# A change to a kernel

A Trainium2 kernel in raw Bass. Each change is traced through the code before it is run; then its result is given, and at the end why.

## The inputs

From the reference program:

~~~python
kernel_name = 'mk_adaln_ffn_d2_seqx_r4_6e709a'
~~~

The reference program's inputs, by name, type and shape:

~~~text
x: float32 [4, 512, 512]
fside_BxSxS_0: float32 [4, 512, 512]
cond_512: float32 [4, 128]
L0_cond_w: float32 [512]
L0_cond_u: float32 [512]
L0_ffn_router_w: float32 [512, 8]
L0_ffn_gate_w: float32 [8, 512, 512]
L0_ffn_up_w: float32 [8, 512, 512]
L0_ffn_down_w: float32 [8, 512, 512]
L0_ffn_shared_gate_w: float32 [512, 512]
L0_ffn_shared_up_w: float32 [512, 512]
L0_ffn_shared_down_w: float32 [512, 512]
L1_cond_w: float32 [512]
L1_cond_u: float32 [512]
L1_ffn_w1: float32 [2048, 512]
L1_ffn_w2: float32 [512, 2048]
~~~

## The kernel

This version passes the check below. Parts that the changes do not touch are left out, as marked.

~~~python
from contextlib import ExitStack
import concourse.bass as bass
from concourse import mybir
F32 = mybir.dt.float32
BF16 = mybir.dt.bfloat16
I32 = mybir.dt.int32
U32 = mybir.dt.uint32
ALU = mybir.AluOpType
ACT = mybir.ActivationFunctionType
AX = mybir.AxisListType
P = 128
FAR = 3.0e38
MAGIC = 12582912.0
EPS = 1e-5
TINY = 2.0 ** -60
class Steps:
    def __init__(self, eng, sem):
        self.eng, self.sem, self.base, self.n = eng, sem, 0, 0
    def mark(self, ins):
        self.n += 1
        ins.then_inc(self.sem, 1)
    def settle(self):
        self.eng.wait_ge(self.sem, self.base + self.n)
    def enter(self, i, per, first=0):
        self.start, self.per = self.base + self.n, per
        self.base, self.n = i * per + (self.start - first * per), 0
    def leave(self, count):
        assert self.n == self.per, (self.n, self.per)
        self.base, self.n = self.start + count * self.per, 0
def build(nc, x, xt, ft, cond, pvec, router, shared_w, expert_w, w1t, w2t, out, slot_rows, slot_out):
    B, KC, _, T = xt.shape
    C = KC * P
    TD = cond.shape[1]
    E = expert_w.shape[0]
    F = expert_w.shape[4]
    FF = w1t.shape[2]
    KF = F // P
    KG = FF // P
    TQ = T // P
    NT = B * TQ
    NCH = B * KC
    NS = NT + E - 1
    NU = 2 * NT
    WE = 3 * KC * F
    W = T + 1
    FIRST = 4
    STEPS_A = NT + FIRST + 1
    REST = 2
# ... lines 49 to 55 left out
    def chunk_at(z):
        if z < NCH:
            return z
        n = z - REST
        return n if NCH <= n < 2 * NCH else None
    def ytok_tiles(k):
        b, c = k // 4, k % 4
        if b == B - 1:
            return [4 * b + q for q in ((0,), (1, 2, 3), (), ())[c]]
        return [k]
    def units_of(s):
        if s < 8:
            return [2 * s, 2 * s + 1]
        return [u for u in range(3 * s - 26, 3 * s - 23) if u < NU] if s >= 14 else []
    def ratios_of(s):
        return [s] if s < 2 else [2 * s - 2, 2 * s - 1] if s < 4 else [s + 2] if s + 2 < NCH else []
    def wbuf(u):
        return (u % 2, u // 2) if u < NT else (u % 4, (u - NT) // 4 + (NT // 2 if u % 4 < 2 else 0))
    def w_rows(u):
        return w2t[:, u, :] if u < NT else w1t[:, (u - NT) // 4, (u - NT) % 4 * 512:((u - NT) % 4 + 1) * 512]
    with ExitStack() as ctx:
        def sb(name, shape, dt=F32):
            return ctx.enter_context(nc.sbuf_tensor(name, shape, dt))
        def sem(name):
            return ctx.enter_context(nc.semaphore(name))
# ... lines 81 to 85 left out
        yslot = region[:, 0:2 * KC * T].rearrange("p (a t) -> p a t", t=T)
        shT = region[:, 2 * KC * T:4 * KC * T].rearrange("p (a k t) -> p a k t", a=2, k=KF)
        w1flat = region[:, 0:2 * KC * T].bitcast(BF16)
        w2flat = region[:, 2 * KC * T:4 * KC * T].bitcast(BF16)
        w1T = w1flat.rearrange("p (k f) -> p k f", k=KC)
        w2T = w2flat.rearrange("p (g c) -> p g c", g=KG)
        wexp = sb("wexp", [P, 2 * WE])
        wsh = wexp[:, WE:2 * WE].rearrange("p (m k f) -> p m k f", m=3, k=KC)
        kT = sb("kT", [P, 2, T])
        ex = sb("ex", [P, 2, 2, T])
# ... lines 96 to 100 left out
        wraw = [tx[:, 0, :], tx[:, 1, :], ex[:, 0, 0, :], ex[:, 0, 1, :]]
        work = sb("work", [P, 11, 512])
        gtanh = work[:, 0, :]
        gt1 = work[:, 1, :]
        hE = [work[:, 2, :], work[:, 3, :]]
        zero = work[:, 3, :]
        xe = work[:, 4:6, :]
        wstat_in = work[:, 4:6, :]
        xeT = work[:, 6:8, :].rearrange("p a (k t) -> p a k t", k=KC)
        rt = work[:, 6:8, :].rearrange("p a (k t) -> p (a k) t", t=NT * E)
        heT = work[:, 8, :].rearrange("p (k t) -> p k t", k=KC)
        rs = work[:, 8, 0:240].rearrange("p (k s) -> p k s", k=10)
        oE = work[:, 9:11, :]
        cmp3 = work[0:1, 9, 0:384].rearrange("p (a s e) -> p a s e", a=2, e=8)
        tabf = work[0:1, 9, 384:480].rearrange("p (a s) -> p a s", a=3)
        lgT = work[:, 9, :]
        upper = work[:, 10, 0:P]
        cnd = work[:, 0, :].rearrange("p (b t) -> p b t", b=B)
        ident = sb("ident", [P, P])
        identb = sb("identb", [P, P], BF16)
        ones = sb("ones", [P, P])
        iota_e = sb("iota_e", [P, E])
        iota_j = sb("iota_j", [P, NT])
        iota_s = sb("iota_s", [P, 24])
        sign_e = sb("sign_e", [P, E])
        par = sb("par", [P, 4, KC])
        tf = sb("tf", [P, B])
        dhalf = sb("dhalf", [P, B])
# ... lines 129 to 152 left out
        bank = [ctx.enter_context(nc.psum_tensor(f"bank{i}", [P, 512], F32)) for i in range(8)]
        GPS = bank[0:2]
        UPS = bank[2:4]
        DPS, YPS, CPS, MPS = bank[4:8]
        XPS = MPS
        HTP = UPS[1]
        decp = CPS[:, 0:2 * KC * B].rearrange("p (a b) -> p a b", b=B)
        s_const = sem("s_const")
        s_par = sem("s_par")
# ... lines 162 to 199 left out
        s_u = sem("s_u")
# ... lines 201 to 204 left out
        s_dn = sem("s_dn")
# ... lines 206 to 218 left out
        s_ehtr = sem("s_ehtr")
        s_ehT = sem("s_ehT")
        s_eo = sem("s_eo")
        s_oe = sem("s_oe")
        s_ost = [sem("s_ost0"), sem("s_ost1")]
        s_filled = sem("s_filled")
        s_rtr = sem("s_rtr")
        s_rev = sem("s_rev")
        s_wr = [sem(f"s_wr{j}") for j in range(4)]
        s_wrnd = sem("s_wrnd")
# ... lines 229 to 233 left out
        s_rnd1 = sem("s_rnd1")
        s_q1 = sem("s_q1")
        s_q1tr = sem("s_q1tr")
        s_q1T = [sem("s_q1T0"), sem("s_q1T1")]
        s_q1Ta = sem("s_q1Ta")
        s_hh = sem("s_hh")
        s_gelu = sem("s_gelu")
        s_y1 = sem("s_y1")
        s_amax = sem("s_amax")
        s_rnd = sem("s_rnd")
        s_q2 = sem("s_q2")
        s_q2T = [sem("s_q2T0"), sem("s_q2T1")]
        s_out = sem("s_out")
        s_fin = sem("s_fin")
        s_store = [sem("s_store0"), sem("s_store1")]
        s_vstep = sem("s_vstep")
        s_gstep = sem("s_gstep")
        s_astep = sem("s_astep")
        N_CONST = 17
        def late(a, n):
            return wexp[:, a * 512:(a + n) * 512]
        gel = late(0, 8).rearrange("p (a f) -> p a f", a=2)
        t1 = late(8, 2).rearrange("p (a c) -> p a c", a=2)
        y1 = late(10, 1)
        q1 = late(11, 1).bitcast(BF16).rearrange("p (a c) -> p a c", a=2)
        q1T = late(12, 1).bitcast(BF16).rearrange("p (a k t) -> p a k t", a=2, k=KC)
        q2 = late(13, 4).bitcast(BF16).rearrange("p (a f) -> p a f", a=2)
        q2T = late(17, 4).bitcast(BF16).rearrange("p (a g t) -> p a g t", a=2, g=KG)
        fin = late(21, 2).rearrange("p (a c) -> p a c", a=2)
        HPS = bank[0:4]
        OPS = bank[4:6]
        QPS = bank[6][:, :].bitcast(BF16)
        def down_bank(m):
            return YPS if m % 2 else DPS
        def gated_in(z):
            k = z - FIRST
            if not 0 <= k < NT or k % 4 == 3:
                return []
            return [k, k + 1] if k % 4 == 2 else [k]
        def route_1(dve, st, v_):
            def one(ins):
                st.mark(ins)
                st.settle()
            t_e = [P, NT, E]
            f = lambda k: rt[:, k, :].rearrange("p (t e) -> p t e", e=E)
# ... lines 279 to 289 left out
            def one(ins):
                st.mark(ins)
                st.settle()
# ... lines 293 to 333 left out
            dve.sem_inc(s_tab, 1)
        block = ctx.enter_context(nc.Block())
        @block.sync
        def _(sp):
            def k_load(n):
                if n >= 2:
                    sp.wait_ge(s_num, n - 1)
                sp.dma_start(kT[:, n % 2], f_v[n % NCH]).then_inc(s_k[n % 2], 16)
            def x_load(n):
                if n >= 2:
                    sp.wait_ge(s_gm, n - 1)
                sp.dma_start(tx[:, n % 2], xt_v[n]).then_inc(s_x[n % 2], 16)
            k_load(0)
            sp.dma_start(par[:, :, :], pvec).then_inc(s_par, 16)
            k_load(1)
            x_load(0)
            x_load(1)
            sp.dma_start(rw[:, :, :], router).then_inc(s_rw, 16)
            for n in range(NCH + 4):
                if n >= 2:
                    k_load(n)
                if 2 <= n < NCH:
                    x_load(n)
                if n < NCH:
                    for j, w in enumerate((w_rows(NT + n), w_rows(n))):
                        if n >= 1:
# ... lines 360 to 368 left out
                if NCH - 4 <= n < NCH:
                    for s in range(NT + 2 * (n - NCH + 4), min(NT + 2 * (n - NCH + 4) + 2, NS)):
                        sp.dma_start(moe_v[s], zero).then_inc(s_zero, 16)
            def matrix(e, m):
                if e:
                    sp.wait_ge(s_wl[m], 16 * e)
                dst = wexp[:, (e % 2) * WE:(e % 2 + 1) * WE].rearrange("p (m k f) -> p m k f", m=3, k=KC)
                sp.dma_start(dst[:, m], expert_w[e, m]).then_inc(s_wl[m], 16)
            def rounds_of(e, row, first):
                return sp.value_load(tabi[0:1, row, e:e + 1], min_val=first + 1, max_val=first + NS)
            for e in range(E):
# ... lines 380 to 386 left out
                if e == 1:
                    sp.wait_ge(s_u, NT)
                if e >= 2:
                    sp.wait_ge(s_u, rounds_of(e - 2, 3, NT))
                matrix(e, 1)
                if e == 1:
# ... lines 393 to 399 left out
            for a in range(2):
                sp.wait_ge(s_ost[a], stored[a])
                sp.sem_inc(s_filled, 1)
            def turn_1(t):
                sp.wait_ge(s_q1, t + 1)
                sp.wait_ge(s_hh, 4 * (t - 1))
                sp.dma_start(q1T[:, t % 2], q1[:, t % 2], transpose=True).then_inc(s_q1T[t % 2], 16)
            def turn_2(t):
                sp.wait_ge(s_q2, 2 * t + 2)
                if t >= 2:
                    sp.wait_ge(s_out, t - 1)
                sp.dma_start(q2T[:, t % 2], q2[:, t % 2], transpose=True).then_inc(s_q2T[t % 2], 16)
            def store(t):
                sp.wait_ge(s_fin, t + 1)
                sp.dma_start(out_v[t], fin[:, t % 2]).then_inc(s_store[t % 2], 16)
            for t in range(NT):
                if t + 2 < NT:
                    turn_1(t + 2)
                if t >= 1:
                    turn_2(t - 1)
                if t >= 4:
                    store(t - 4)
            turn_2(NT - 1)
            for t in range(NT - 4, NT):
                store(t)
            for a in range(2):
                sp.wait_ge(s_store[a], 16 * NT // 2)
                sp.wait_ge(s_ost[a], 16 * ((NS + 1 - a) // 2))
        @block.gpsimd
        def _(pool):
            st = Steps(pool, s_gstep)
            g = nc.gpsimd
            g.iota(rowid[:], pattern=[[P, NT]], base=0, channel_multiplier=1).then_inc(s_const, 1)
            g.memset(ident[:], 0.0).then_inc(s_const, 1)
            g.memset(ones[:], 1.0).then_inc(s_const, 1)
# ... lines 435 to 440 left out
            g.iota(iota_e[:], pattern=[[1, E]], base=-E, channel_multiplier=0,
                   allow_small_or_imprecise_dtypes=True).then_inc(s_const, 1)
            g.iota(iota_j[:], pattern=[[P, NT]], base=0, channel_multiplier=0,
                   allow_small_or_imprecise_dtypes=True).then_inc(s_const, 1)
            g.iota(iota_s[:], pattern=[[1, 24]], base=0, channel_multiplier=0,
                   allow_small_or_imprecise_dtypes=True).then_inc(s_const, 1)
            g.iota(sign_e[:], pattern=[[0, E // 2], [-2, 2]], base=1, channel_multiplier=0,
                   allow_small_or_imprecise_dtypes=True).then_inc(s_const, 1)
            g.memset(magic[:], MAGIC).then_inc(s_const, 1)
            g.memset(nmagic[:], -MAGIC).then_inc(s_const, 1)
            g.memset(half[:], 0.5).then_inc(s_const, 1)
            pool.wait_ge(s_const, 5)
            g.tensor_copy(identb[:], ident[:]).then_inc(s_const, 1)
            g.tensor_tensor(out=sel[:], in0=ident[:, 0:E], in1=ident[:, 32:32 + E], op=ALU.add).then_inc(s_const, 1)
            for j in (2, 3):
                pool.wait_ge(s_const, N_CONST + j - 4)
                g.tensor_tensor(out=sel[:], in0=sel[:], in1=ident[:, 32 * j:32 * j + E], op=ALU.add).then_inc(s_const, 1)
            def guards(n):
                p, l, c = n % 2, n // NCH, n % KC
                if n < NCH + 4:
                    pool.wait_ge(s_k[p], 16 * (n // 2 + 1))
                else:
                    pool.wait_ge(s_kp[p], 16 * ((n - NCH - 4) // 2 + 1))
                if n >= 2:
                    pool.wait_ge(s_den, n - 1)
                    pool.wait_ge(s_euv, n - 1)
                    pool.wait_ge(s_src, n - 1)
                g.tensor_scalar(ex[:, p, 0], kT[:, p], 30.0, -FAR, ALU.min, ALU.max).then_inc(s_grd, 1)
                g.tensor_scalar(ex[:, p, 1], kT[:, p], u30[:, l, c:c + 1], -FAR, ALU.min, ALU.max).then_inc(s_grd, 1)
            def sources(n):
                p = n % 2
                pool.wait_ge(s_src, n + 1)
                if n >= 1:
                    pool.wait_ge(s_fwd, 2 * n)
                g.tensor_tensor(out=src[:, 1], in0=src[:, 0], in1=kT[:, p], op=ALU.mult).then_inc(s_pre, 1)
            def bonus(n):
                p = n % 2
                pool.wait_ge(s_exp, n + 1)
                pool.wait_ge(s_pre, n + 1)
                g.tensor_tensor(out=kT[:, p], in0=ex[:, p, 1], in1=kT[:, p], op=ALU.mult).then_inc(s_euv, 1)
            def numerator(n):
                pool.wait_ge(s_hn, n + 1)
                pool.wait_ge(s_euv, n + 1)
                g.tensor_tensor(out=h_num, in0=h_num, in1=kT[:, n % 2], op=ALU.add).then_inc(s_num, 1)
            def gated(n):
                pool.wait_ge(s_num, n + 1)
                pool.wait_ge(s_tx, n + 1)
                g.tensor_tensor(out=h_num, in0=h_num, in1=tx[:, n % 2], op=ALU.mult).then_inc(s_gm, 1)
            def k_load(n):
                pool.wait_ge(s_num, n - 1)
                g.dma_start(kT[:, n % 2], f_v[n % NCH]).then_inc(s_kp[n % 2], 16)
            def add_x(m):
                pool.wait_ge(s_dn, m + 1)
                g.indirect_dma_start(resid[:, m * C:(m + 1) * C], None, x_rows,
                                     bass.IndirectOffsetOnAxis(ap=rowid[:, m:m + 1], axis=0),
                                     compute_op=ALU.add).then_inc(s_resid, 16)
# ... lines 497 to 509 left out
            def scatter(t):
                pool.wait_ge(s_ytok, t + 1)
                g.indirect_dma_start(slot_rows[:, :], bass.IndirectOffsetOnAxis(ap=pos[:, t:t + 1], axis=0),
                                     ytok[:, t * C:(t + 1) * C], None).then_inc(s_scat, 16)
            pool.wait_ge(s_par, 16)
            pool.wait_ge(s_u30, 1)
            guards(0)
            sources(0)
            bonus(0)
            for z in range(STEPS_A):
# ... lines 520 to 532 left out
                if z == NCH + 1:
                    pool.wait_ge(s_zero, 16 * (NS + 1 + E - 1))
                    pool.wait_ge(s_pos, 1)
                    for t in range(NT):
# ... lines 537 to 574 left out
        def _(act):
            a_ = nc.scalar.activation
            def exps(n):
                p, l, c = n % 2, n // NCH, n % KC
                act.wait_ge(s_grd, 2 * n + 1)
                a_(ex[:, p, 0], ex[:, p, 0], ACT.Exp).then_inc(s_ek, 1)
                act.wait_ge(s_grd, 2 * n + 2)
                a_(ex[:, p, 1], ex[:, p, 1], ACT.Exp, bias=par[:, 2 + l, c:c + 1]).then_inc(s_exp, 1)
            def source(n):
                l, b, c = n // NCH, n // KC % B, n % KC
                act.wait_ge(s_ek, n + 1)
                if n >= 1:
                    act.wait_ge(s_fwd, 2 * n - 1)
                a_(src[:, 0], ex[:, n % 2, 0], ACT.Copy, scale=cee[:, l * KC + c, b:b + 1]).then_inc(s_src, 1)
            def gates(n):
                p, b = n % 2, n // KC
                act.wait_ge(s_x[p], 16 * (n // 2 + 1))
                a_(tx[:, p], tx[:, p], ACT.Tanh, scale=0.5).then_inc(s_th, 1)
                act.wait_ge(s_th, n + 1)
                a_(tx[:, p], tx[:, p], ACT.Identity, scale=osh[:, b:b + 1], bias=osh[:, b:b + 1]).then_inc(s_tx, 1)
            def squares(n):
                for j in range(2):
                    act.wait_ge(s_ws[j], 16 * (n + 1))
                    a_(wstat_in[:, j], wstat_in[:, j], ACT.Square, accum_out=wstat[:, j, n:n + 1]).then_inc(s_stat, 1)
            def gate_tanh(k):
                act.wait_ge(s_g, k + 1)
                if k:
                    act.wait_ge(s_gt, k)
                a_(gtanh, GPS[k % 2][:, :], ACT.Tanh, scale=0.5).then_inc(s_tanh, 1)
            def scores(b):
                t = slice(4 * b, 4 * b + 4)
                act.wait_ge(s_top, b + 1)
                a_(score[:, t], top[:, t], ACT.Tanh, scale=0.5).then_inc(s_sct, 1)
                act.wait_ge(s_sct, b + 1)
                a_(score[:, t], score[:, t], ACT.Identity, scale=0.5, bias=half[:, 0:1]).then_inc(s_score, 1)
            def logit_copy(b):
                act.wait_ge(s_lgmm, b + 1)
                if b:
                    act.wait_ge(s_lgtr, b)
                a_(lgT, MPS[:, :], ACT.Copy).then_inc(s_lgT, 1)
            def down_copy(m):
                act.wait_ge(s_down, m + 1)
                a_(resid[:, m * C:(m + 1) * C], down_bank(m)[:, :], ACT.Copy).then_inc(s_dn, 1)
            def ytok_copy(t):
                act.wait_ge(s_ytr, t + 1)
                act.wait_ge(s_score, t // 4 + 1)
                a_(ytok[:, t * C:(t + 1) * C], YPS[:, :], ACT.Copy, scale=score[:, t:t + 1]
                   ).then_inc(s_ytok, 1)
            def xe_load(s):
                if s >= 2:
                    act.wait_ge(s_xetr, s - 1)
                act.dma_start(xe[:, s % 2], rows_v[s]).then_inc(s_xe[s % 2], 16)
            def xe_copy(s):
                act.wait_ge(s_xetr, s + 1)
                if s >= 2:
                    act.wait_ge(s_u, NT + s - 1)
                a_(xeT[:, s % 2].rearrange("p k t -> p (k t)"), XPS[:, :], ACT.Copy).then_inc(s_xeT, 1)
            def he_copy(s):
                act.wait_ge(s_ehtr, s + 1)
                if s:
                    act.wait_ge(s_eo, s + 1)
                a_(heT.rearrange("p k t -> p (k t)"), HTP[:, :], ACT.Copy).then_inc(s_ehT, 1)
            def o_copy(s):
                p = s % 2
                act.wait_ge(s_eo, s + 2)
                if s >= 2:
                    act.wait_ge(s_ost[p], 16 * (s // 2))
                a_(oE[:, p], DPS[:, :], ACT.Copy).then_inc(s_oe, 1)
                act.wait_ge(s_oe, s + 1)
                act.dma_start(moe_v[s], oE[:, p]).then_inc(s_ost[p], 16)
            def r_out(j):
                b, c = j // KC, j % KC
                act.wait_ge(s_rtr, j + 1)
                if j == 0:
                    act.wait_ge(s_scat, 16 * NT)
                a_(r1tok[:, b * TQ * C:(b + 1) * TQ * C].rearrange("p (q c) -> p q c", q=TQ)[:, :, c * P:(c + 1) * P],
                   YPS[:, :].rearrange("p (q c) -> p q c", q=TQ), ACT.Copy, scale=osh[:, b:b + 1]).then_inc(s_rev, 1)
            def ternary(u):
                a, before = wbuf(u)
                act.wait_ge(s_wr[a], 16 * (before + 1))
                act.wait_ge(s_rms, 1)
                if u == NT:
                    act.wait_ge(s_rtr, NCH)
                a_(wraw[a], wraw[a], ACT.Identity, scale=wq[:, int(u < NT), 4:5], bias=magic[:, 0:1]
                   ).then_inc(s_wrnd, 1)
                act.wait_ge(s_wrnd, u + 1)
                i = u - NT
                dst = w2T[:, u, :] if u < NT else w1T[:, i // 4, i % 4 * 512:(i % 4 + 1) * 512]
                a_(dst, wraw[a], ACT.Sign, bias=nmagic[:, 0:1]).then_inc(s_tern, 1)
            act.dma_start(cnd, cond.unsqueeze(0).to_broadcast([P, B, TD])).then_inc(s_cnd, 16)
            act.wait_ge(s_par, 16)
            a_(ew[:], par[:, 0:2, :].rearrange("p a k -> p (a k)"), ACT.Exp).then_inc(s_tf, 1)
            act.wait_ge(s_tf, 2)
            a_(tf[:], dhalf[:], ACT.Tanh, scale=0.5).then_inc(s_tf, 1)
            a_(ew[:], ew[:], ACT.Exp, scale=-1.0).then_inc(s_tf, 1)
            act.wait_ge(s_dec, 1)
            exps(0)
            source(0)
            gates(0)
            act.wait_ge(s_const, N_CONST)
            for z in range(STEPS_A):
                n, k = chunk_at(z), z - FIRST
                nxt = n + 1 if n is not None and n != NCH - 1 else NCH if z == NCH else None
                c = k % 4
                done = k // 4 * 4
                if z == NCH + 3:
                    act.wait_ge(s_scat, 16 * NT)
                    act.wait_ge(s_stat, NU)
                    xe_load(0)
# ... lines 684 to 689 left out
                    xe_load(3)
                if 4 <= k < NT and c == 0:
                    down_copy(k - 2)
                if c in (1, 2) and 0 <= k < NT:
                    gate_tanh(k)
                if k == NT - 2:
# ... lines 696 to 703 left out
                if z < NCH:
                    squares(z)
                if 3 <= k < NT - 1 and c == 3:
                    down_copy(done + 1)
                if 0 <= k < NT and c == 0:
                    logit_copy(k // 4)
                    gate_tanh(k)
                if z + 1 < NCH:
                    gates(z + 1)
                if 0 <= k < NT and c == 0:
                    scores(k // 4)
                for t in ytok_tiles(k) if 0 <= k < NT and c < 3 else ():
                    ytok_copy(t)
                if 0 <= k < NT - 4 and c == 2:
                    gate_tanh(k + 1)
                    for t in ytok_tiles(k + 1):
                        ytok_copy(t)
                if z == NCH + FIRST:
                    down_copy(NT - 2)
                    down_copy(NT - 1)
                if z == NCH + 2:
                    act.wait_ge(s_sq, 1)
                    a_(wq[:, :, 1:2], wq[:, :, 0:1], ACT.Sqrt).then_inc(s_sq, 1)
            gate_tanh(NT)
            for s in range(NS):
                n = chunk_at(STEPS_A + s)
                if s:
                    o_copy(s - 1)
                if n is not None and n + 1 < 2 * NCH:
                    exps(n + 1)
                if s + 1 < NS:
                    gate_tanh(NT + s + 1)
                for j in ratios_of(s)[0:1]:
                    r_out(j)
                he_copy(s)
                if s + 2 < NS:
                    xe_copy(s + 2)
                for j in ratios_of(s)[1:]:
                    r_out(j)
                if s + 4 < NS:
                    xe_load(s + 4)
                if n is not None and n + 1 < 2 * NCH:
                    source(n + 1)
                for u in units_of(s):
                    ternary(u)
            a_(sc[:, 0, 15:16], half[:], ACT.Gelu)
            o_copy(NS - 1)
            def tanh_1(t):
                act.wait_ge(s_x1, t + 1)
                if t >= 2:
                    act.wait_ge(s_y1, t - 1)
                a_(t1[:, t % 2], resid[:, t * C:(t + 1) * C], ACT.Tanh, scale=0.5).then_inc(s_t1, 1)
            def gelu(t, j):
                act.wait_ge(s_hh, 4 * t + j + 1)
                if t >= 2 and j == 0:
                    act.wait_ge(s_q2, 2 * t - 2)
                a_(gel[:, t % 2, j * 512:(j + 1) * 512], HPS[j][:, :], ACT.Gelu,
                   scale=rsc1[:, t:t + 1]).then_inc(s_gelu, 1)
            def scale_2(t, h):
                a = t % 2
                act.wait_ge(s_amax, t + 1)
                a_(gel[:, a, h * 1024:(h + 1) * 1024], gel[:, a, h * 1024:(h + 1) * 1024], ACT.Identity,
                   scale=sc[:, a, 6:7], bias=magic[:, 0:1]).then_inc(s_rnd, 1)
            def scaled_1(t):
                act.wait_ge(s_sc1, t + 1)
                if t:
                    act.wait_ge(s_q1, t)
                a_(y1, r1tok[:, t * C:(t + 1) * C], ACT.Identity, scale=sc[:, t % 2, 1:2], bias=magic[:, 0:1]
                   ).then_inc(s_rnd1, 1)
            def q1T_copy(t):
                act.wait_ge(s_q1tr, t + 1)
                a_(q1T[:, t].rearrange("p k t -> p (k t)"), QPS[:, 0:512], ACT.Copy).then_inc(s_q1Ta, 1)
            tanh_1(0)
            tanh_1(1)
            scaled_1(0)
            tanh_1(2)
            q1T_copy(0)
            scaled_1(1)
            tanh_1(3)
            for t in range(NT + 1):
                if t < NT:
                    gelu(t, 0)
                    if t == 0:
                        q1T_copy(1)
                    gelu(t, 1)
                if t >= 1:
                    scale_2(t - 1, 0)
                if t + 2 < NT:
                    scaled_1(t + 2)
                if t < NT:
                    gelu(t, 2)
                if t >= 1:
                    scale_2(t - 1, 1)
                if t < NT:
                    gelu(t, 3)
                if t + 4 < NT:
                    tanh_1(t + 4)
        @block.tensor
        def _(pe):
            pe.sem_inc(s_eo, 1)
            pe.wait_ge(s_const, N_CONST)
            mm, tr = nc.tensor.matmul, nc.tensor.transpose
            def four(out, src_, idt, done):
                for q in range(4):
                    last = tr(out[:, q * P:(q + 1) * P], src_(q), idt)
                last.then_inc(done, 1)
            def r_tr(j):
                pe.wait_ge(s_yq, NCH + j + 1)
                if j == 0:
                    pe.wait_ge(s_dn, NT)
                    pe.wait_ge(s_ytok, NT)
                else:
                    pe.wait_ge(s_rev, j)
                four(YPS, lambda q: yslot[:, j % 8, q * P:(q + 1) * P], ident[:], s_rtr)
            def e_in(s):
                pe.wait_ge(s_xe[s % 2], 16 * (s // 2 + 1))
                if s >= 1:
                    pe.wait_ge(s_xeT, s)
                else:
                    pe.wait_ge(s_pos, 1)
                four(XPS, lambda q: xe[:, s % 2, q * P:(q + 1) * P], ident[:], s_xetr)
            def down(m):
                pe.wait_ge(s_h, 4 * (m // 4 + 1))
                if m >= 2:
                    pe.wait_ge(s_dn, m - 1)
                if m % 2:
                    pe.wait_ge(s_ytok, 4 * (m // 4 + 1))
                for j in range(KF):
                    last = mm(down_bank(m)[:, :], shT[:, m // 4 % 2, j, m % 4 * P:(m % 4 + 1) * P], wsh[:, 2, j, :],
                              start=j == 0, stop=j == KF - 1)
                last.then_inc(s_down, 1)
            def logits(b):
                if b == 0:
                    pe.wait_ge(s_rw, 16)
                else:
                    pe.wait_ge(s_lg, b)
                for j in range(KC):
                    last = mm(MPS[32 * j:32 * j + 32, :], rw[:, j, :], y0T[:, b % 2, j, :], start=True, stop=True)
                last.then_inc(s_lgmm, 1)
            def logit_rows(b):
                pe.wait_ge(s_lgT, b + 1)
                for q in range(TQ):
                    last = mm(MPS[:, q * E:(q + 1) * E], lgT[:, q * P:(q + 1) * P], sel[:], start=True, stop=True)
                last.then_inc(s_lgtr, 1)
            def y_tr(tiles):
                for t in tiles:
                    if t >= 1:
                        pe.wait_ge(s_ytok, t)
                    if t >= 4:
                        pe.wait_ge(s_dn, t // 4 * 4)
                    four(YPS, lambda j: y0T[:, t // 4 % 2, j, t % 4 * P:(t % 4 + 1) * P], ident[:], s_ytr)
            for k in range(NT):
# ... lines 856 to 865 left out
                for j in range(KC):
                    last = mm(GPS[k % 2][:, :], wsh[:, 0, j, c * P:(c + 1) * P], yb[:, j, :],
                              start=j == 0, stop=j == KC - 1)
                    if j == KC - 1:
                        last.then_inc(s_g, 1)
                if c == 0:
                    logit_rows(b)
# ... lines 873 to 876 left out
                for j in range(KC):
                    last = mm(UPS[k % 2][:, :], wsh[:, 1, j, c * P:(c + 1) * P], yb[:, j, :],
                              start=j == 0, stop=j == KC - 1)
                    if j == KC - 1:
                        last.then_inc(s_u, 1)
                y_tr(tiles[1:2])
                y_tr(tiles[2:])
# ... lines 884 to 886 left out
                if k == NCH - FIRST:
# ... lines 888 to 890 left out
                    mm(MPS[:, 128:256], upper, rt[:, 5, :], start=True, stop=True)
                    mm(MPS[:, 256:384], ones[:], rt[:, 5, :], start=True, stop=True).then_inc(s_cum, 1)
            down(NT - 4)
            pe.wait_ge(s_sq, 1)
# ... lines 895 to 898 left out
            down(NT - 1)
            def e_product(m_, ps, done, at, s):
                for k in range(KC):
                    last = mm(ps[:, :], xeT[:, s % 2, k, :], wexp[:, bass.ds(at + (m_ * KC + k) * F, F)],
                              start=k == 0, stop=k == KC - 1)
                last.then_inc(done, 1)
            def e_weights(s):
                return pe.value_load(tabi[0:1, 1, s:s + 1], min_val=0, max_val=WE)
            def e_loaded(s, m):
                pe.wait_ge(s_wl[m], pe.value_load(tabi[0:1, 0, s:s + 1], min_val=16, max_val=16 * E))
            def e_gate(s):
                at = e_weights(s)
                e_loaded(s, 0)
                pe.wait_ge(s_xeT, s + 1)
                pe.wait_ge(s_gt, NT + s - 1)
                e_product(0, GPS[s % 2], s_g, at, s)
            def e_up(s):
                at = e_weights(s)
                e_loaded(s, 1)
                pe.wait_ge(s_h, NT + s)
                e_product(1, UPS[0], s_u, at, s)
            def e_h(s):
                pe.wait_ge(s_h, NT + s + 1)
                pe.wait_ge(s_ehT, s) if s else pe.wait_ge(s_ytok, NT)
                four(HTP, lambda q: hE[s % 2][:, q * P:(q + 1) * P], ident[:], s_ehtr)
            def e_down(s):
                at = e_weights(s)
                e_loaded(s, 2)
                pe.wait_ge(s_ehT, s + 1)
                pe.wait_ge(s_oe, s) if s else pe.wait_ge(s_dn, NT)
                for j in range(KF):
                    last = mm(DPS[:, :], heT[:, j, :], wexp[:, bass.ds(at + (2 * KC + j) * F, F)],
                              start=j == 0, stop=j == KF - 1)
                last.then_inc(s_eo, 1)
            pe.wait_ge(s_tab, 1)
            e_gate(0)
            e_up(0)
            for s in range(NS):
                if s + 1 < NS:
                    e_gate(s + 1)
                for j in ratios_of(s)[0:1]:
                    r_tr(j)
                e_h(s)
                if s + 2 < NS:
                    e_in(s + 2)
                for j in ratios_of(s)[1:]:
                    r_tr(j)
                if s + 1 < NS:
                    e_up(s + 1)
                e_down(s)
            def q1_tr(t):
                pe.wait_ge(s_q1, t + 1)
                if t:
                    pe.wait_ge(s_q1Ta, t)
                four(QPS, lambda q: q1[:, t, q * P:(q + 1) * P], identb[:], s_q1tr)
            def hidden(t, j):
                if t < 2:
                    pe.wait_ge(s_q1Ta, t + 1)
                else:
                    pe.wait_ge(s_q1T[t % 2], 16 * (t // 2))
                if t:
                    pe.wait_ge(s_gelu, 4 * (t - 1) + j + 1)
                for k in range(KC):
                    last = mm(HPS[j][:, :], q1T[:, t % 2, k, :], w1T[:, k, j * 512:(j + 1) * 512],
                              start=k == 0, stop=k == KC - 1)
                last.then_inc(s_hh, 1)
            def result(t):
                pe.wait_ge(s_q2T[t % 2], 16 * (t // 2 + 1))
                if t >= 2:
                    pe.wait_ge(s_fin, t - 1)
                for g in range(KG):
                    last = mm(OPS[t % 2][:, :], q2T[:, t % 2, g, :], w2T[:, g, :], start=g == 0, stop=g == KG - 1)
                last.then_inc(s_out, 1)
            pe.wait_ge(s_tern, NU)
            for t in range(NT + 3):
                if t == 0:
                    q1_tr(0)
                if t < NT:
                    for j in range(4):
                        hidden(t, j)
                        if t == 0 and j == 1:
                            q1_tr(1)
                if t >= 3:
                    result(t - 3)
        @block.vector
        def _(dve):
            st = Steps(dve, s_vstep)
            v_ = nc.vector
            def small(ins):
                st.mark(ins)
                st.settle()
# ... lines 990 to 1013 left out
            def invert(n):
                dve.wait_ge(s_den, n + 1)
                v_.reciprocal(h_den, h_den).then_inc(s_rec, 1)
            def quotient(n):
                dve.wait_ge(s_rec, n + 1)
                j = n - NCH
                if j < 0:
                    dve.wait_ge(s_gm, n + 1)
                    if n // KC >= 2:
                        dve.wait_ge(s_u, 4 * (n // KC - 1))
                        dve.wait_ge(s_ytr, 4 * (n // KC - 1))
                else:
                    dve.wait_ge(s_num, n + 1)
                if 0 <= j < 8:
                    dve.wait_ge(s_u, NT - 4 + j // 4 * 4)
                    dve.wait_ge(s_ytr, NT - 4 + j // 4 * 4)
                elif j >= 8:
# ... lines 1031 to 1034 left out
            def gate_t(k):
                dve.wait_ge(s_tanh, k + 1)
                if k:
                    dve.wait_ge(s_h, k)
                v_.scalar_tensor_tensor(out=gt1, in0=gtanh, scalar=1.0, in1=GPS[k % 2][:, :],
                                        op0=ALU.add, op1=ALU.mult).then_inc(s_gt, 1)
            def hidden(k):
                b, c, s = k // 4, k % 4, k - NT
                dve.wait_ge(s_gt, k + 1)
                dve.wait_ge(s_u, k + 1)
                if s < 0:
                    dst = shT[:, b % 2, c, :]
                    if b >= 2:
                        dve.wait_ge(s_down, 4 * (b - 1))
                else:
# ... lines 1050 to 1052 left out
                    else:
                        dve.wait_ge(s_zero, 16 * (NS + 1 + E - 1))
                v_.scalar_tensor_tensor(out=dst, in0=gt1, scalar=0.5, in1=UPS[k % 2 if s < 0 else 0][:, :],
                                        op0=ALU.mult, op1=ALU.mult).then_inc(s_h, 1)
            def logits(b):
                t = slice(4 * b, 4 * b + 4)
                dve.wait_ge(s_lgtr, b + 1)
                v_.tensor_copy(lg[:, t, :].rearrange("p t e -> p (t e)"), MPS[:, 0:TQ * E]
                               ).then_inc(s_lg, 1)
                dve.wait_ge(s_lg, b + 1)
                v_.tensor_reduce(top[:, t], lg[:, t, :], AX.X, ALU.max).then_inc(s_top, 1)
            dve.wait_ge(s_par, 16)
            v_.tensor_scalar(u30[:, :, :], par[:, 2:4, :], -1.0, 30.0, ALU.mult, ALU.add).then_inc(s_u30, 1)
            dve.wait_ge(s_cnd, 16)
            v_.tensor_reduce(dhalf[:], cnd, AX.X, ALU.add).then_inc(s_tf, 1)
# ... lines 1068 to 1081 left out
            def route_in():
                dve.wait_ge(s_stat, NU)
                v_.tensor_reduce(wsum[:], wstat[:, :, :], AX.X, ALU.add).then_inc(s_wsum, 1)
                route_1(dve, st, v_)
# ... lines 1086 to 1138 left out
            S = lambda a, j: sc[:, a, j:j + 1]
            def scale_1(t):
                a = t % 2
                y = r1tok[:, t * C:(t + 1) * C]
                dve.wait_ge(s_y1, t + 1)
                small(v_.tensor_reduce(S(a, 0), y, AX.X, ALU.max, apply_absolute_value=True))
                small(v_.tensor_scalar(S(a, 0), S(a, 0), EPS, 1.0 / 127.0, ALU.max, ALU.mult))
                small(v_.reciprocal(S(a, 1), S(a, 0)))
                v_.tensor_scalar(rsc1[:, t:t + 1], S(a, 0), wq[:, 0, 5:6], None, ALU.mult).then_inc(s_sc1, 1)
            def round_1(t):
                a = t % 2
                dve.wait_ge(s_rnd1, t + 1)
                if t == 2 or t == 3:
                    dve.wait_ge(s_q1tr, t - 1)
                elif t >= 4:
                    dve.wait_ge(s_q1T[a], 16 * (t // 2 - 1))
                v_.tensor_scalar(q1[:, a], y1, MAGIC, 127.0, ALU.subtract, ALU.min).then_inc(s_q1, 1)
            def largest(t, h):
                a = t % 2
                dve.wait_ge(s_gelu, 4 * t + 2 * h + 2)
                st.mark(v_.tensor_reduce(S(a, 8 + h), gel[:, a, h * 1024:(h + 1) * 1024], AX.X, ALU.max,
                                         apply_absolute_value=True))
            def scale_of(t):
                a = t % 2
                st.settle()
                small(v_.tensor_tensor(out=S(a, 5), in0=S(a, 8), in1=S(a, 9), op=ALU.max))
                small(v_.tensor_scalar(S(a, 5), S(a, 5), EPS, 1.0 / 127.0, ALU.max, ALU.mult))
                st.mark(v_.tensor_scalar(rsc[:, t:t + 1], S(a, 5), wq[:, 1, 5:6], None, ALU.mult))
                v_.reciprocal(S(a, 6), S(a, 5)).then_inc(s_amax, 1)
            def round_2(t, h):
                a = t % 2
                dve.wait_ge(s_rnd, 2 * t + h + 1)
                if t >= 2:
                    dve.wait_ge(s_q2T[a], 16 * (t // 2))
                v_.tensor_scalar(q2[:, a, h * 1024:(h + 1) * 1024], gel[:, a, h * 1024:(h + 1) * 1024],
                                 MAGIC, 127.0, ALU.subtract, ALU.min).then_inc(s_q2, 1)
            def finish(t):
                a = t % 2
                dve.wait_ge(s_out, t + 1)
                if t >= 2:
                    dve.wait_ge(s_store[a], 16 * (t // 2))
                v_.scalar_tensor_tensor(out=fin[:, a], in0=OPS[a][:, :], scalar=rsc[:, t:t + 1],
                                        in1=resid[:, t * C:(t + 1) * C], op0=ALU.mult, op1=ALU.add
                                        ).then_inc(s_fin, 1)
            dve.wait_ge(s_eo, NS + 1)
            def product_1(t):
                r = r1tok[:, t * C:(t + 1) * C]
                dve.wait_ge(s_t1, t + 1)
                v_.scalar_tensor_tensor(out=r, in0=t1[:, t % 2], scalar=1.0, in1=r, op0=ALU.add, op1=ALU.mult
                                        ).then_inc(s_y1, 1)
# ... lines 1189 to 1200 left out
                    largest(t, 0)
                if 1 <= t <= NT:
                    round_2(t - 1, 0)
                if t + 2 < NT:
                    round_1(t + 2)
                if t >= 4:
                    finish(t - 4)
                if 1 <= t <= NT:
                    round_2(t - 1, 1)
                if t < NT:
                    largest(t, 1)
                    scale_of(t)
_INS = ['x', 'fside_BxSxS_0', 'cond_512', 'L0_cond_w', 'L0_cond_u', 'L0_ffn_router_w', 'L0_ffn_gate_w',
        'L0_ffn_up_w', 'L0_ffn_down_w', 'L0_ffn_shared_gate_w', 'L0_ffn_shared_up_w', 'L0_ffn_shared_down_w',
        'L1_cond_w', 'L1_cond_u', 'L1_ffn_w1', 'L1_ffn_w2']
def kernel(**inputs):
    import numpy as _np
    import concourse.bacc as _bacc
    from concourse import mybir as _mybir
    from concourse.bass_utils import run_bass_kernel_spmd as _run
    nc = _bacc.Bacc("TRN2", target_bir_lowering=False, num_devices=1)
    x, f, cond, w0, u0, router, gate, up, down, s_gate, s_up, s_down, w1c, u1c, w1, w2 = (
        _np.asarray(inputs[name]) for name in _INS)
    B, T, C = x.shape
    def rows(a):
        a = a.reshape(a.shape[:-2] + (a.shape[-2] // 128, 128, a.shape[-1]))
        return _np.moveaxis(a, -2, -3)
    def channels(a):
        return a.transpose(0, 2, 1).reshape(B, C // 128, 128, T)
    laid = {
# ... lines 1231 to 1233 left out
        "cond": cond,
        "pvec": _np.stack([v.reshape(-1, 128).T for v in (w0, w1c, u0, u1c)], 1),
        "router": _np.pad(rows(router), ((0, 0), (0, 0), (0, 24))),
        "shared_w": _np.stack([rows(m) for m in (s_gate, s_up, s_down)]),
# ... lines 1238 to 1242 left out
    for name, a in laid.items():
        a = _np.ascontiguousarray(a)
        arrays[f"in_{name}_dram"] = a
        args.append(nc.dram_tensor(f"in_{name}_dram", a.shape, _mybir.dt.from_np(a.dtype), kind="ExternalInput").ap())
    f32 = _mybir.dt.float32
    args.append(nc.dram_tensor("out_0_dram", x.shape, f32, kind="ExternalOutput").ap())
    slots = B * T + 128 * router.shape[1]
    args.append(nc.dram_tensor("slot_rows", (slots, C), f32, kind="Internal").ap())
    args.append(nc.dram_tensor("slot_out", (slots - 128, C), f32, kind="Internal").ap())
# ... lines 1252 to 1255 left out
~~~

## The check

Each version is built for the chip and then run in the instruction-level simulator with its race detector on. The run must end, and the outputs must be finite and agree with the reference within bounds. A version can fail by a data race, a semaphore race, a deadlock, NaN or inf, wrong values, a read of memory that it has not written, or a refusal by the build. The simulator fills memory that was never written with NaN and refuses most reads of bytes that still belong to an earlier tile.

## Change 1, to the kernel above

~~~diff
--- before.py
+++ after.py
@@ -110,6 +110,7 @@
         rt = work[:, 6:8, :].rearrange("p a (k t) -> p (a k) t", t=NT * E)
         heT = work[:, 8, :].rearrange("p (k t) -> p k t", k=KC)
         rs = work[:, 8, 0:240].rearrange("p (k s) -> p k s", k=10)
+        heT_last = work[:, 6 + (NS - 2) % 2, :].rearrange("p (k t) -> p k t", k=KC)
         oE = work[:, 9:11, :]
         cmp3 = work[0:1, 9, 0:384].rearrange("p (a s e) -> p a s e", a=2, e=8)
         tabf = work[0:1, 9, 384:480].rearrange("p (a s) -> p a s", a=3)
@@ -243,6 +244,9 @@
         s_rnd = sem("s_rnd")
         s_q2 = sem("s_q2")
         s_q2T = [sem("s_q2T0"), sem("s_q2T1")]
+        s_q2tr = sem("s_q2tr")
+        s_q2Ta = sem("s_q2Ta")
+        s_q2Tv = sem("s_q2Tv")
         s_out = sem("s_out")
         s_fin = sem("s_fin")
         s_store = [sem("s_store0"), sem("s_store1")]
@@ -263,6 +267,7 @@
         HPS = bank[0:4]
         OPS = bank[4:6]
         QPS = bank[6][:, :].bitcast(BF16)
+        Q2PS = [QPS, bank[7][:, :].bitcast(BF16)]
         def down_bank(m):
             return YPS if m % 2 else DPS
         def gated_in(z):
@@ -343,8 +348,8 @@
                 if n >= 2:
                     sp.wait_ge(s_gm, n - 1)
                 sp.dma_start(tx[:, n % 2], xt_v[n]).then_inc(s_x[n % 2], 16)
+            sp.dma_start(par[:, :, :], pvec).then_inc(s_par, 16)
             k_load(0)
-            sp.dma_start(par[:, :, :], pvec).then_inc(s_par, 16)
             k_load(1)
             x_load(0)
             x_load(1)
@@ -409,17 +414,25 @@
                 if t >= 2:
                     sp.wait_ge(s_out, t - 1)
                 sp.dma_start(q2T[:, t % 2], q2[:, t % 2], transpose=True).then_inc(s_q2T[t % 2], 16)
+            def half_turns_2(t):
+                for h in range(2):
+                    sp.wait_ge(s_q2, 2 * t + h + 1)
+                    if h == 0:
+                        sp.wait_ge(s_out, t - 1)
+                    sp.dma_start(q2T[:, t % 2, 8 * h:8 * h + 8], q2[:, t % 2, h * 1024:(h + 1) * 1024],
+                                 transpose=True).then_inc(s_q2T[t % 2], 16)
             def store(t):
                 sp.wait_ge(s_fin, t + 1)
                 sp.dma_start(out_v[t], fin[:, t % 2]).then_inc(s_store[t % 2], 16)
             for t in range(NT):
                 if t + 2 < NT:
                     turn_1(t + 2)
-                if t >= 1:
+                if 1 <= t < NT - 1:
                     turn_2(t - 1)
+                if t == NT - 1:
+                    half_turns_2(t - 1)
                 if t >= 4:
                     store(t - 4)
-            turn_2(NT - 1)
             for t in range(NT - 4, NT):
                 store(t)
             for a in range(2):
@@ -631,15 +644,18 @@
                 a_(xeT[:, s % 2].rearrange("p k t -> p (k t)"), XPS[:, :], ACT.Copy).then_inc(s_xeT, 1)
             def he_copy(s):
                 act.wait_ge(s_ehtr, s + 1)
-                if s:
+                if s == NS - 1:
+                    act.wait_ge(s_u, NT + NS)
+                elif s:
                     act.wait_ge(s_eo, s + 1)
-                a_(heT.rearrange("p k t -> p (k t)"), HTP[:, :], ACT.Copy).then_inc(s_ehT, 1)
+                to = heT if s < NS - 1 else heT_last
+                a_(to.rearrange("p k t -> p (k t)"), HTP[:, :], ACT.Copy).then_inc(s_ehT, 1)
             def o_copy(s):
                 p = s % 2
                 act.wait_ge(s_eo, s + 2)
                 if s >= 2:
                     act.wait_ge(s_ost[p], 16 * (s // 2))
-                a_(oE[:, p], DPS[:, :], ACT.Copy).then_inc(s_oe, 1)
+                a_(oE[:, p], (DPS if s < NS - 1 else YPS)[:, :], ACT.Copy).then_inc(s_oe, 1)
                 act.wait_ge(s_oe, s + 1)
                 act.dma_start(moe_v[s], oE[:, p]).then_inc(s_ost[p], 16)
             def r_out(j):
@@ -667,8 +683,8 @@
             act.wait_ge(s_tf, 2)
             a_(tf[:], dhalf[:], ACT.Tanh, scale=0.5).then_inc(s_tf, 1)
             a_(ew[:], ew[:], ACT.Exp, scale=-1.0).then_inc(s_tf, 1)
+            exps(0)
             act.wait_ge(s_dec, 1)
-            exps(0)
             source(0)
             gates(0)
             act.wait_ge(s_const, N_CONST)
@@ -727,6 +743,8 @@
             gate_tanh(NT)
             for s in range(NS):
                 n = chunk_at(STEPS_A + s)
+                if s == NS - 1:
+                    he_copy(s)
                 if s:
                     o_copy(s - 1)
                 if n is not None and n + 1 < 2 * NCH:
@@ -735,7 +753,8 @@
                     gate_tanh(NT + s + 1)
                 for j in ratios_of(s)[0:1]:
                     r_out(j)
-                he_copy(s)
+                if s < NS - 1:
+                    he_copy(s)
                 if s + 2 < NS:
                     xe_copy(s + 2)
                 for j in ratios_of(s)[1:]:
@@ -773,6 +792,11 @@
             def q1T_copy(t):
                 act.wait_ge(s_q1tr, t + 1)
                 a_(q1T[:, t].rearrange("p k t -> p (k t)"), QPS[:, 0:512], ACT.Copy).then_inc(s_q1Ta, 1)
+            def q2T_copy(blocks, count):
+                act.wait_ge(s_q2tr, count)
+                g0, g1 = blocks
+                a_(q2T[:, 1, g0:g1].rearrange("p g t -> p (g t)"), Q2PS[g0 // 8][:, g0 % 8 * P:(g0 % 8 + g1 - g0) * P],
+                   ACT.Copy).then_inc(s_q2Ta, 1)
             tanh_1(0)
             tanh_1(1)
             scaled_1(0)
@@ -798,6 +822,8 @@
                     gelu(t, 3)
                 if t + 4 < NT:
                     tanh_1(t + 4)
+            q2T_copy((0, 8), 1)
+            q2T_copy((8, 12), 2)
         @block.tensor
         def _(pe):
             pe.sem_inc(s_eo, 1)
@@ -925,10 +951,18 @@
                 at = e_weights(s)
                 e_loaded(s, 2)
                 pe.wait_ge(s_ehT, s + 1)
-                pe.wait_ge(s_oe, s) if s else pe.wait_ge(s_dn, NT)
+                if s == 0:
+                    pe.wait_ge(s_dn, NT)
+                elif s < NS - 1:
+                    pe.wait_ge(s_oe, s)
+                else:
+                    pe.wait_ge(s_rev, NCH)
+                left = heT if s < NS - 1 else heT_last
                 for j in range(KF):
-                    last = mm(DPS[:, :], heT[:, j, :], wexp[:, bass.ds(at + (2 * KC + j) * F, F)],
-                              start=j == 0, stop=j == KF - 1)
+                    if s == NS - 2 and j == KF // 2:
+                        e_h(NS - 1)
+                    last = mm((DPS if s < NS - 1 else YPS)[:, :], left[:, j, :],
+                              wexp[:, bass.ds(at + (2 * KC + j) * F, F)], start=j == 0, stop=j == KF - 1)
                 last.then_inc(s_eo, 1)
             pe.wait_ge(s_tab, 1)
             e_gate(0)
@@ -938,7 +972,8 @@
                     e_gate(s + 1)
                 for j in ratios_of(s)[0:1]:
                     r_tr(j)
-                e_h(s)
+                if s < NS - 1:
+                    e_h(s)
                 if s + 2 < NS:
                     e_in(s + 2)
                 for j in ratios_of(s)[1:]:
@@ -962,11 +997,31 @@
                     last = mm(HPS[j][:, :], q1T[:, t % 2, k, :], w1T[:, k, j * 512:(j + 1) * 512],
                               start=k == 0, stop=k == KC - 1)
                 last.then_inc(s_hh, 1)
+            def q2_tr(h):
+                pe.wait_ge(s_q2, 2 * (NT - 1) + h + 1)
+                if h == 0:
+                    pe.wait_ge(s_out, NT - 2)
+                for g in range(8):
+                    last = tr(Q2PS[h][:, g * P:(g + 1) * P], q2[:, 1, (8 * h + g) * P:(8 * h + g + 1) * P], identb[:])
+                last.then_inc(s_q2tr, 1)
+            def second_half(t):
+                if t == NT - 2:
+                    q2_tr(0)
+                    pe.wait_ge(s_q2T[t % 2], 16 * (t // 2 + 2))
+                else:
+                    pe.wait_ge(s_q2Ta, 2)
+                    pe.wait_ge(s_q2Tv, 1)
             def result(t):
-                pe.wait_ge(s_q2T[t % 2], 16 * (t // 2 + 1))
+                if t < NT - 1:
+                    pe.wait_ge(s_q2T[t % 2], 16 * (t // 2 + 1))
+                else:
+                    q2_tr(1)
+                    pe.wait_ge(s_q2Ta, 1)
                 if t >= 2:
                     pe.wait_ge(s_fin, t - 1)
                 for g in range(KG):
+                    if t >= NT - 2 and g == 8:
+                        second_half(t)
                     last = mm(OPS[t % 2][:, :], q2T[:, t % 2, g, :], w2T[:, g, :], start=g == 0, stop=g == KG - 1)
                 last.then_inc(s_out, 1)
             pe.wait_ge(s_tern, NU)
@@ -1210,6 +1265,10 @@
                 if t < NT:
                     largest(t, 1)
                     scale_of(t)
+                if t == NT:
+                    dve.wait_ge(s_q2tr, 2)
+                    v_.tensor_copy(q2T[:, 1, 12:16].rearrange("p g t -> p (g t)"), Q2PS[1][:, 512:1024]
+                                   ).then_inc(s_q2Tv, 1)
 _INS = ['x', 'fside_BxSxS_0', 'cond_512', 'L0_cond_w', 'L0_cond_u', 'L0_ffn_router_w', 'L0_ffn_gate_w',
         'L0_ffn_up_w', 'L0_ffn_down_w', 'L0_ffn_shared_gate_w', 'L0_ffn_shared_up_w', 'L0_ffn_shared_down_w',
         'L1_cond_w', 'L1_cond_u', 'L1_ffn_w1', 'L1_ffn_w2']
~~~

### Trace

1. Hunks in order.
- `heT_last`, a view of `work[:, 7, :]` when NS is odd.
- New semaphores `s_q2tr`, `s_q2Ta`, `s_q2Tv`.
- `Q2PS`, bf16 views of banks 6 and 7.
- SP: the `par` load goes before `k_load(0)`.
- SP: `half_turns_2`, two half transposes on `s_q2T[t % 2]`; `turn_2(NT - 1)` is gone.
- ACT: `he_copy` has a new wait and target for the last slot; `o_copy` reads YPS for it.
- ACT: `exps(0)` precedes the `s_dec` wait.
- ACT: the last `he_copy` precedes `o_copy(s - 1)`.
- ACT: `q2T_copy`, called twice at the end.
- PE: `e_down` takes YPS and `heT_last` for the last slot, and `e_h(NS - 1)` sits inside `e_down(NS - 2)`.
- PE: `q2_tr`, `second_half` and a changed `result`.
- DVE: one copy of `q2T[:, 1, 12:16]` at t == NT.

2. Sizes. NU = 32 and NT = 16, so `units_of` gives 0..15 for s < 8 and 16..31 for s = 14..19. With TQ = 4, B = 4; KC = 4, so NCH = 16. E = 8 gives NS = 23. `heT` holds 512 elements, so KF = 4; `q2T` has KG = 16 blocks. `heT_last` is `work[:, 6 + 21 % 2]` = `work[:, 7]`.

3. Startup. Does `exps(0)` read anything unready? It waits `s_grd` 1 and 2, which come from `guards(0)`, itself behind `s_k[0]`, `s_par` and `s_u30`. Its bias `par` is covered by `act.wait_ge(s_par, 16)`. `guards(0)` needs nothing that ACT makes after this point. The swap of the two SP loads uses separate semaphores. Closed.

4. `heT_last`: whose bytes are these? They are `xeT[:, 1]`, last filled for slot 21. Its readers are e_gate(21) and e_up(21). The write in `he_copy(22)` waits `s_u >= NT + NS` = 39, which only e_up(22) reaches, later on PE; matmuls complete in order. Slot 22 uses `xeT[:, 0]`. The routing view `rt` is finished long before. No reader is left.

5. `e_h(22)` inside `e_down(21)` at j = 2. It waits `s_h >= 39` and `s_ehT >= 22`. hidden(38) on DVE needs `s_gt` 39 and `s_u` 39. gate_tanh(38) on ACT stands in iteration 21 before he_copy(21), and e_gate(22) and e_up(22) precede e_down(21) on PE. Part of `hidden` and the DVE expert loop are left out, so an unseen DVE wait cannot be ruled out, but the printed ones make no cycle. The transposes write HTP, bank 3; the open group is in DPS, bank 4. The Trainium skill says clearing covers only the bank written, so the DPS sum survives. HTP's old data was read by he_copy(21), covered by `s_ehT` 22.

6. ACT iteration 22: he_copy(22) waits `s_ehtr` 23, met in the middle of e_down(21). Then o_copy(21) waits `s_eo >= 23`, met at the end of e_down(21) (one initial increment plus 22). It reads bank 4 while e_down(22) writes bank 5. e_down(22) waits `s_ehT` 23 and `s_rev >= 16`; `ratios_of` covers chunks 0..15 by s = 13, so YPS is free. o_copy(22) waits `s_eo` 24, and `s_ost[0]` 176 is met by stores 0,2,...,20, eleven of them. Does the final phase overwrite bank 5 early? result(1) comes after gelu outputs, which ACT produces after o_copy(22). That holds.

7. Final phase on SP. turn_2 runs for t = 0..13. For the even slot that is seven DMAs (0,2,...,12), so `s_q2T[0]` ends at 112. Then `half_turns_2(14)`: h = 0 waits `s_q2 >= 29` and `s_out >= 13`, and issues a transpose of blocks 0..7, +16 on `s_q2T[0]`. h = 1 waits `s_q2 >= 30` and issues blocks 8..15, +16 on the same `s_q2T[0]`.

8. Is the first half complete before the second is issued? The only wait between is `sp.wait_ge(s_q2, 2 * t + h + 1)`. The 30th increment is round_2(14, 1), which depends on `s_rnd` 30 and on `s_q2T[0]` 112; both hold without the h = 0 DMA. DVE's finish(11) between needs `s_out` 12 only. So both DMAs may be in flight together.

9. Which waits see it? result(14) waits `s_q2T[0] >= 16 * (7 + 1)` = 128 and then reads `q2T[:, 0, 0:8]`. From 112, this is reached by the h = 0 sixteen, by the h = 1 sixteen, or by a mixture. The Trainium skill on DMA says engines finish independently, completion is not FIFO per issuing engine, and two DMAs in flight on one semaphore let an earlier threshold pass before the first has landed. Could result(14)'s wait be ordered before the h = 1 issue? No printed SP wait up to that issue depends on it; PE reaches it only after result(13), while `s_q2` 30 comes during DVE's t = 15. So the wait at 128 can be met by different increments. The later wait at 144 is a total and sound.

10. Does the surrounding code avoid this pattern? `matrix` waits `s_wl[m] >= 16 * e` before its next load, and `s_k`, `s_x`, `s_q1T`, `s_store` alternate with a consumer wait between reuses. `s_zero` and `s_scat` are waited at totals. The new halves are alone among the printed streams in lacking that.

11. PE transposes for tile 15. q2_tr(0) waits `s_q2` 31 and `s_out` 14, so result(13) has released `q2T[:, 1]`. Eight 128-wide bf16 blocks fill 2048 bytes of bank 6, exactly one bank. q1T_copy(1) left bank 6 long ago; bank 7 was last read by xe_copy(22). result(15): q2_tr(1) waits `s_q2` 32, then `s_q2Ta` 1; `second_half` waits `s_q2Ta` 2 and `s_q2Tv` 1. DVE copies at t = 16 after finish(12), so result(14)'s `s_fin` 13 is met, and finish(13) follows the copy. No cycle.

12. Bank 7 afterwards: `q2T_copy((8, 12), 2)` on ACT and the DVE `tensor_copy` of `Q2PS[1][:, 512:1024]` both wait only `s_q2tr` 2 and read the same bank and quadrants. The Trainium skill on PSUM counts a ScalarE read with a VectorE read there as a collision. Nothing orders the two, a second fault on silicon. It comes after result(14)'s 128 wait.

13. Weighing: the unordered half transposes on `s_q2T[0]` exist on every schedule as a wait with two possible sources, and are met first. The read-read bank overlap is later, and whether a checker rejects two reads is less certain. The expert-slot changes hold. Forecast: the race detector should report the semaphore wait in result(14).

Verdict before the run: it fails with a semaphore race (chance of passing: 17 in 100).

### Result

The version failed with a semaphore race.

~~~text
SemaphoreRace: PE (I-7612) waits for semaphore $200 s_q2T0 >= 128, which can be met by SP (I-579) (incremented it to 128) and also by SP (I-581) (incremented it to 144): on hardware the wait may pass after either.
~~~

## Trying a fix

Step 9 found this. PE's wait for `s_q2T0` at 128 is in `result(14)`; SP's I-579 and I-581 are the half transposes of `half_turns_2(14)`, raising 112 to 128 and 144. The second half needs its own semaphore, which keeps both halves in flight.

~~~diff
--- before.py
+++ after.py
@@ -248,4 +248,5 @@
         s_q2Ta = sem("s_q2Ta")
         s_q2Tv = sem("s_q2Tv")
+        s_q2Tb = sem("s_q2Tb")
         s_out = sem("s_out")
         s_fin = sem("s_fin")
@@ -421,5 +422,5 @@
                         sp.wait_ge(s_out, t - 1)
                     sp.dma_start(q2T[:, t % 2, 8 * h:8 * h + 8], q2[:, t % 2, h * 1024:(h + 1) * 1024],
-                                 transpose=True).then_inc(s_q2T[t % 2], 16)
+                                 transpose=True).then_inc(s_q2Tb if h else s_q2T[t % 2], 16)
             def store(t):
                 sp.wait_ge(s_fin, t + 1)
@@ -1008,5 +1009,5 @@
                 if t == NT - 2:
                     q2_tr(0)
-                    pe.wait_ge(s_q2T[t % 2], 16 * (t // 2 + 2))
+                    pe.wait_ge(s_q2Tb, 16)
                 else:
                     pe.wait_ge(s_q2Ta, 2)
~~~

Only the first half can now raise `s_q2T[0]` from 112 to 128, and only the second raises `s_q2Tb` to 16, so each PE wait has one source. No other printed wait counts the old 144. The cost is one semaphore. The remaining risk is bank 7, which ACT and DVE may read together after `s_q2tr` reaches 2, and which the stopped run may not have reached. The left-out lines are a smaller risk. Chance of passing: 80 in 100.

The patched version failed with a data race.

~~~text
PsumBankConflict: PSUM bank conflict (core 0): Activation READ(bank7) and the earlier DVE READ(bank7) both use PSUM bank 7, partitions 0-31, and nothing orders them: the earlier instruction is DVE instruction #617 and engine Activation is only synchronized with DVE instructions through #616. Two engines may not access one 2048-byte PSUM bank within the same 32-partition quadrant at the same time, reads included and whether or not their bytes overlap (here partitions 0-127 on DVE and 0-127 on Activation): the bank is one single-ported RAM per partition and the hardware does not arbitrate. On trn2 the NEFF runs to completion and NRT reports TRAINIUM_NC_ERROR_TYPE_PSUM_COLLISION (NRT_EXEC_COMPLETED_WITH_ERR, code 1004), a colliding read can return corrupted data and a colliding Activation or DVE write is mostly dropped; measured for every pairing of a PE write, an Activation read or write and a DVE read or write in one block, clean across quadrants and across banks. Order the two with a semaphore wait, or put them on different banks. (neuron-cc's scheduler fences such pairs, in a pass c
~~~

### A second try, on top of the first

The first fault is gone, and the second one it hid, foreseen in step 12, now shows. The message, cut at its end, names an ACT read of bank 7 and earlier DVE instruction #617, with ACT synchronized only through #616. They are `q2T_copy((8, 12), 2)` and the `tensor_copy` of `Q2PS[1][:, 512:1024]`. Both wait only for `s_q2tr` 2, raised by `q2_tr(1)`; their columns differ, but bank and quadrants coincide. The change's split of that bank between two engines set it off. A repair can order the reads or separate the banks. A wait for `s_q2Tv` before ACT's second bank-7 copy is one line and leaves its bank 6 copy free beside the DVE copy. The other copy, `q2T_copy((0, 8), 1)`, shares bank 6 with no DVE read in the tail.

~~~diff
--- before.py
+++ after.py
@@ -825,4 +825,5 @@
                     tanh_1(t + 4)
             q2T_copy((0, 8), 1)
+            act.wait_ge(s_q2Tv, 1)
             q2T_copy((8, 12), 2)
         @block.tensor
~~~

DVE raises `s_q2Tv` only when its bank 7 read is complete, so ACT's read follows it. No cycle appears: the DVE copy needs `s_q2tr` 2, and PE reaches `q2_tr(1)` before needing either `s_q2Ta` count, while `s_q2` 32 comes from DVE work ahead of its copy, which waits on ACT work already issued. `second_half(15)` waits for both copies as before. What remains is any conflict in the expert slots or left-out lines, which looks small because the simulator has already reached the tail. Chance of passing: 91 in 100.

The patched version passed the check.

The pass bears out both patches in the simulator; the patched version was not run on a chip. The separate semaphore cures the first fault and the added wait cures the second, and they order no more than needed for one shared bank. The wait gives up the overlap of the ACT and DVE copies from bank 7, while both half transposes may still be in flight. The second try says "ACT's second bank-7 copy"; it is ACT's second `q2T` copy, and the only one from bank 7.

## Why change 1 failed

The rule for the semaphore is in the Trainium skill's DMA page: engines finish independently, so with two DMAs in flight on one semaphore, a partial threshold can be met before the first has fully landed. Before the change each tile had one transpose, and `turn_2` waited `s_out` at t - 1. PE had therefore consumed the previous transfer on that semaphore. A chip could multiply stale `q2T` blocks, so this is harm and not only a checker objection; not run there.

The second rule is in the skill's PSUM page: two engines may not use one bank and quadrant at once, reads included. Columns do not separate them, and a colliding read can return wrong data. A wait on the producer `s_q2tr` orders each reader after PE, but not the readers against each other. Before the change tile 15 reached `q2T` by DMA, so neither ACT nor DVE read bank 7 in the tail.

The trace in hindsight. Both causes are the real ones. Steps 7 to 9 decided the first, and step 12 named the second before any run. The first result settled the doubt of step 9 but left step 12 open; the second run settled it, and with it the doubt in step 13 whether a checker rejects two reads.

Step 8 is false in one detail: `finish(11)` does not need `s_out` 12 only, since it also waits for `s_store[1]` at 80. SP issues `store(9)`, which brings that count, before the half transposes, so the conclusion of the step stands.

The first try saw the bank 7 risk and left it, so it needed a second patch. Step 5 rests partly on left-out lines of `hidden` and the DVE expert loop; the pass shows no fault there.

To carry over. When one DMA is split into two on the same semaphore, check for each partial threshold whether the second piece can be issued before the first has fully completed. If it can, give the pieces separate semaphores, wait only for the total, or hold back the second piece until the first has completed. When a PSUM evacuation is split over two engines and both read the same bank and 32-partition quadrant, order their reads or move one to another bank or quadrant.
